# A change to a kernel

A Trainium2 kernel in raw Bass for eight cores. Each change is traced through the code before it is run; then its result is given, and at the end why.

## The inputs

From the reference program:

~~~python
kernel_name = 'mk_macaron_d2_jaxref_r8_dd94d2'
~~~

The reference program's inputs, by name, type and shape, before any split over the cores:

~~~text
L0_attn_x_bld: float32 [16, 512, 128]
L0_attn_Wq: float32 [128, 16, 64]
L0_attn_Wkv_down: float32 [128, 32]
L0_attn_Wk_up: float32 [32, 16, 64]
L0_attn_Wv_up: float32 [32, 16, 64]
L0_attn_Wout: float32 [16, 64, 128]
L0_ffn_gate_w: float32 [128, 8]
L0_ffn_gate_b: float32 [8]
L0_ffn_expert_w: float32 [8, 128, 128]
L0_ffn_expert_b: float32 [8, 128]
L1_attn_w_qkv: float32 [128, 3072]
L1_attn_w_out: float32 [1024, 128]
L1_attn_b_out: float32 [128]
L1_attn_w_th: float32 [16, 16]
L1_ffn_prototypes: float32 [32, 128]
L1_ffn_B: float32 [32, 16, 128]
L1_ffn_A: float32 [32, 128, 16]
L1_ffn_bias: float32 [32, 128]
L1_ffn_temp: float32 []
~~~

## The kernel

This version passes the check below. Parts that the changes do not touch are left out, as marked.

~~~python
import concourse.bass as bass
from concourse import mybir
from contextlib import ExitStack
F32 = mybir.dt.float32
BF16 = mybir.dt.bfloat16
F32R = mybir.dt.float32r
ALU = mybir.AluOpType
ACT = mybir.ActivationFunctionType
AX = mybir.AxisListType
P = 128
CORES = 8
NB, L, D = 16 // CORES, 512, 128
NT = L // P
H, HD = 16, 64
HG = 4
NG = H // HG
NC = H // 2
NE = 8
LD = 32
NPROTO, RANK = 32, 16
# ... lines 21 to 34 left out
        self.sem, self.per = nc.alloc_semaphore(name), per
    def at(self, use, k=None):
        return use * self.per + (self.per if k is None else k)
class Chain(Signal):
    def begin(self, use):
        self.count = use * self.per
    def step(self):
        self.count += 1
        return self.count
class Side:
# ... lines 45 to 47 left out
    def start(self, plan, slots):
        assert not self.plan
        self.plan, self.length, self.slots, self.slot = list(plan), len(plan), slots, 0
# ... lines 51 to 54 left out
    def tick(self, n=1):
        self.slot += n
        self.run_to(max(0, self.length - self.length * self.slot // self.slots))
    def finish(self):
        self.run_to(0)
# ... lines 60 to 119 left out
        self.norm = Norm(nc, sb, m, "moe")
# ... lines 121 to 128 left out
        self.xnT = sb("moe_xnT", [P, L])
# ... lines 130 to 134 left out
        self.parts, self.pairs, self.summed, self.done = s("parts", NT), s("pairs_summed", NT), s("parts_summed", NT), s("x_added", NT)
# ... lines 136 to 140 left out
        nc, m, norm = self.nc, self.m, self.norm
# ... lines 142 to 233 left out
        def tick(use, b, t):
            if t == 1:
                self.norm.pool_rstd(pool, use)
            elif t in (13, 15, 17, 19):
                k = (t - 13) // 2
                q = k % 2
                pool.wait_ge(self.parts.sem, self.parts.at(use, k + 1))
                nc.gpsimd.tensor_tensor(self.sum2[:, q], self.part[:, q, 0:2], self.part[:, q, 2:4], ALU.add).then_inc(self.pairs.sem, 1)
                pool.wait_ge(self.pairs.sem, self.pairs.at(use, k + 1))
                if k >= 2:
                    pool.wait_ge(self.done.sem, self.done.at(use, k - 1))
                nc.gpsimd.tensor_tensor(self.total[:, q], self.sum2[:, q, 0], self.sum2[:, q, 1], ALU.add).then_inc(self.summed.sem, 1)
        return tick
    def tensor(self, pe):
        nc, m, norm = self.nc, self.m, self.norm
# ... lines 249 to 280 left out
class Proto:
# ... lines 282 to 285 left out
        self.norm = Norm(nc, sb, m, "proto")
# ... lines 287 to 296 left out
        self.xnT = sb("proto_xnT", [P, L])
# ... lines 298 to 302 left out
        self.o, self.done = s("up"), s("x_added")
# ... lines 304 to 309 left out
    def vector(self, dve):
        nc, m, norm = self.nc, self.m, self.norm
        d2, eq, key, first, second, small, top, near = self.d2, self.eq, self.key, self.first, self.second, self.small, self.top, self.near
        def smallest(value, onehot, at, done):
# ... lines 314 to 321 left out
            dve.wait_ge(top.sem, top.step())
            nc.vector.tensor_tensor(onehot, key[:, :, :], bc(kmax, 2, NPROTO), ALU.is_equal).then_inc(done.sem, 1)
# ... lines 324 to 329 left out
        def tick(use, b, t):
            if t == 0:
                if use:
                    dve.wait_ge(self.done.sem, self.done.at(use - 1))
# ... lines 334 to 337 left out
            elif t == 6:
                near.begin(use)
                dve.wait_ge(self.cross.sem, self.cross.at(use))
                nc.vector.scalar_tensor_tensor(d2[:, :, :], m.side[1][:, 0:P].rearrange("p (k n) -> p k n", n=NPROTO),
                                               -2.0, bc(m.proto_sq[:, :], 1, NT), ALU.mult, ALU.add).then_inc(near.sem, 1)
                dve.wait_ge(near.sem, near.step())
                dve.wait_ge(self.sq.sem, self.sq.at(use))
                nc.vector.tensor_tensor(d2[:, :, :], d2[:, :, :], bc(self.x2[:, :], 2, NPROTO), ALU.add).then_inc(near.sem, 1)
                dve.wait_ge(near.sem, near.step())
                nc.vector.tensor_scalar(d2[:, :, :], d2[:, :, :], 0.0, None, ALU.max).then_inc(near.sem, 1)
                dve.wait_ge(near.sem, near.step())
            elif t == 7:
                top.begin(use)
                smallest(d2[:, :, :], first[:, :, :], 0, top)
                dve.wait_ge(top.sem, top.step())
                nc.vector.scalar_tensor_tensor(self.rest[:, :, :], first[:, :, :], BIG, d2[:, :, :], ALU.mult, ALU.add).then_inc(top.sem, 1)
                dve.wait_ge(top.sem, top.step())
            elif t == 8:
                smallest(self.rest[:, :, :], second[:, :, :], 2, self.pair_done)
            elif t == 10:
                dve.wait_ge(self.dist_done.sem, self.dist_done.at(use))
                nc.vector.tensor_tensor(small[:, 4, :], self.dist[:, 1, :], self.dist[:, 0, :], ALU.subtract).then_inc(self.gap.sem, 1)
            elif t == 12:
                dve.wait_ge(self.pair_done.sem, self.pair_done.at(use))
                dve.wait_ge(self.e_done.sem, self.e_done.at(use))
                nc.vector.tensor_scalar(small[:, 6, :], small[:, 5, :], 1.0, None, ALU.add).then_inc(top.sem, 1)
                dve.wait_ge(top.sem, top.step())
                nc.vector.reciprocal(small[:, 7, :], small[:, 6, :]).then_inc(top.sem, 1)
                dve.wait_ge(top.sem, top.step())
# ... lines 367 to 369 left out
                dve.wait_ge(top.sem, top.step())
# ... lines 371 to 373 left out
                dve.wait_ge(top.sem, top.step())
                nc.vector.tensor_tensor(self.w[:, :, :], first[:, :, :], second[:, :, :], ALU.add).then_inc(self.w_done.sem, 1)
# ... lines 376 to 378 left out
            elif t == 24:
                dve.wait_ge(self.o.sem, self.o.at(use))
                xb = m.x[:, b * NT:(b + 1) * NT, :]
                nc.vector.tensor_tensor(xb, xb, m.side[0].rearrange("p (k o) -> p k o", o=D), ALU.add).then_inc(self.done.sem, 1)
        return tick
    def scalar(self, act):
        nc, m = self.nc, self.m
        def tick(use, b, t):
# ... lines 387 to 394 left out
            elif t == 11:
                act.wait_ge(self.gap.sem, self.gap.at(use))
                nc.scalar.activation(self.small[:, 5, :], self.small[:, 4, :], ACT.Exp, scale=m.neg_inv_t[:, 0:1]).then_inc(self.e_done.sem, 1)
            elif t == 14:
                act.wait_ge(self.wt_ps.sem, self.wt_ps.at(use))
                nc.scalar.copy(self.wT[:, :], m.side[1][:, 0:P]).then_inc(self.wt_sb.sem, 1)
# ... lines 401 to 408 left out
        def tick(use, b, t):
            if t == 1:
                self.norm.pool_rstd(pool, use)
            elif t == 9:
                pool.wait_ge(self.pair_done.sem, self.pair_done.at(use))
                nc.gpsimd.tensor_tensor(self.dist[:, :, :], self.small[:, 0:3:2, :], m.half[:, :, :], ALU.pow).then_inc(self.dist_done.sem, 1)
        return tick
    def tensor(self, pe):
        nc, m, norm = self.nc, self.m, self.norm
# ... lines 418 to 472 left out
class Fold:
# ... lines 474 to 478 left out
        self.products, self.copied = s("products", 5), s("products_copied", 5)
# ... lines 480 to 484 left out
    def vector(self, dve):
        nc, m = self.nc, self.m
        def tick(use, b, t):
            if t == 0:
                nc.vector.tensor_reduce(m.row_mask[:, :], m.ident[:, :].rearrange("p (g l) -> p l g", l=DL),
                                        AX.X, ALU.add).then_inc(self.mask_done.sem, 1)
                nc.vector.tensor_tensor(m.proto2[:, :], m.protoT[:, :], m.protoT[:, :], ALU.mult).then_inc(self.sq_done.sem, 1)
                dve.wait_ge(self.mask_done.sem, 1)
                nc.vector.tensor_tensor(m.kron[:, :, :], bc(m.th_rows[:, :], 2, DL), bc(m.row_mask[:, :], 1, H),
                                        ALU.mult).then_inc(self.kron_done.sem, 1)
            elif t == 1:
                x, y = m.temp[:, 0:1], m.temp[:, 1:2]
                self.temp.begin(0)
                nc.vector.tensor_scalar(y, x, -1.0, None, ALU.mult).then_inc(self.temp.sem, 1)
                dve.wait_ge(self.temp.sem, self.temp.step())
                nc.vector.tensor_tensor(y, x, y, ALU.max).then_inc(self.temp.sem, 1)
                dve.wait_ge(self.temp.sem, self.temp.step())
                nc.vector.tensor_scalar(y, y, 0.1, -1.0, ALU.max, ALU.mult).then_inc(self.temp.sem, 1)
                dve.wait_ge(self.temp.sem, self.temp.step())
                nc.vector.reciprocal(m.neg_inv_t[:, :], y)
        return tick
    def tensor(self, pe):
        nc, m = self.nc, self.m
        def mix(n):
            if n:
                pe.wait_ge(self.copied.sem, n)
            nc.tensor.matmul(m.side[(n + 1) % 2], m.kron[:, :, :].rearrange("p h l -> p (h l)"),
                             m.rows[:, n * L:(n + 1) * L], start=True, stop=True).then_inc(self.products.sem, 1)
        def tick(use, b, t):
            if t == 1:
                pe.wait_ge(*m.side_free_for_fold)
                pe.wait_ge(self.sq_done.sem, 1)
                nc.tensor.matmul(m.side[0][:, 0:NPROTO], m.ones[:, :], m.proto2[:, :], start=True, stop=True).then_inc(self.products.sem, 1)
                pe.wait_ge(self.kron_done.sem, 1)
                pe.wait_ge(self.rows_in.sem, 16)
                mix(0)
            elif t == 3:
                mix(1)
                mix(2)
            elif t == 5:
                mix(3)
        return tick
    def scalar(self, act):
        nc, m = self.nc, self.m
        def copy_mixed(n):
            act.wait_ge(self.products.sem, n + 2)
            nc.scalar.copy(m.fold_buf[:, n * L:(n + 1) * L], m.side[(n + 1) % 2]).then_inc(self.copied.sem, 1)
        def tick(use, b, t):
            if t == 2:
                act.wait_ge(self.products.sem, 1)
                nc.scalar.copy(m.proto_sq[:, :], m.side[0][:, 0:NPROTO]).then_inc(self.copied.sem, 1)
                act.wait_ge(self.rows_in.sem, 16)
                copy_mixed(0)
            elif t == 4:
                copy_mixed(1)
                copy_mixed(2)
            elif t == 6:
                copy_mixed(3)
# ... lines 543 to 545 left out
    def sync(self, sp):
# ... lines 547 to 549 left out
        sp.dma_start(m.rows[:, :], self.per_g.rearrange("g (l e) o -> (g l) (e o)", l=DL)).then_inc(self.rows_in.sem, 16)
        sp.wait_ge(self.rows_in.sem, 16)
        sp.wait_ge(self.copied.sem, 5)
        sp.dma_start(self.per_h.rearrange("h (l e) o -> (h l) (e o)", l=DL), m.fold_buf[:, :]).then_inc(self.m1_out.sem, 16)
        sp.wait_ge(self.m1_out.sem, 16)
        sp.dma_start(m.M1[:, :, :], self.per_h.rearrange("h d o -> d h o")).then_inc(self.m1_in.sem, 16)
        sp.wait_ge(self.m1_in.sem, 16)
class Latent:
# ... lines 558 to 586 stand in the diff
        self.nmax = sb("latent_nmax", [P, 2, HG])
# ... lines 588 to 594 stand in the diff
        before = sum(1 + (v % NT >= 2) for v in range(u))
        n = (self.unit(u)[1] + 1) * P
# ... lines 597 to 608 stand in the diff
    def by_dve(self, job):
# ... lines 610 to 616 stand in the diff
        return sum(self.by_dve(j) == dve for j in self.turn_jobs[:n])
    def freed(self, job):
        kind, b, n = job
# ... lines 620 to 648 stand in the diff
                dve.wait_ge(self.exp.sem, self.exp.at(u))
                nc.vector.reciprocal(self.rinv[:, u % 4, :], self.rsum[:, u % 4, :]).then_inc(self.inv.sem, 1)
        def copy_back(jobs):
            for job in jobs:
                if self.by_dve(job):
                    _, u, k = job
                    dve.wait_ge(self.turned.sem, self.turn_jobs.index(job) + 1)
                    nc.vector.tensor_copy(self.pT[:, u % 2, k, :], self.bank(job)).then_inc(self.back[True].sem, 1)
        def add(outs):
            for job in outs:
                _, b, qb = job
                dve.wait_ge(self.o.sem, self.o.at(b, qb + 1))
                xq = m.x[:, b * NT + qb, :]
                nc.vector.tensor_tensor(xq, xq, self.bank(job)[:, 0:D], ALU.add).then_inc(self.added.sem, 1)
        dve.wait_ge(m.moe.done.sem, m.moe.done.at(0))
        norm.vector_stats(dve, 0, 0)
# ... lines 665 to 712 stand in the diff
                if not self.by_dve(job):
                    _, u, k = job
# ... lines 715 to 747 stand in the diff
    def pool(self, pool, side):
        nc = self.nc
        def normalise(u):
            if 0 <= u < self.UNITS:
                pool.wait_ge(self.inv.sem, self.inv.at(u))
                for start, end in self.halves(u)[1]:
                    pu = self.p[:, u % 4, :, start:end]
                    nc.gpsimd.tensor_tensor(pu, pu, bc(self.rinv[:, u % 4, :], 2, end - start), ALU.mult).then_inc(self.normed.sem, 1)
        self.norm.pool_rstd(pool, 0)
# ... lines 757 to 768 stand in the diff
        taken = iter(enumerate(self.jobs))
# ... lines 770 to 778 stand in the diff
            for job in jobs:
                _, b, n = job
                bank = take(job)
                pe.wait_ge(norm.out.sem, norm.out.at(b))
                if n == 1:
                    for k in range(NT):
# ... lines 785 to 805 stand in the diff
                bank = take(job)
                pe.wait_ge(self.normed.sem, self.halves(u)[0] + 1 + k // 2)
                for j in range(HG):
# ... lines 809 to 827 stand in the diff
                bank = take(job)
                pe.wait_ge(self.z_sb.sem, self.z_sb.at(u))
                for g in range(NG):
                    last = nc.tensor.matmul(bank[:, 0:D], self.zT[:, b, qb, g, :], m.Wvo0[:, g, :], start=(g == 0), stop=(g == NG - 1))
                last.then_inc(self.o.sem, 1)
# ... lines 833 to 857 stand in the diff
class Local:
    NBK, WB = L // P, P // QW
    NPJ = H + NG
    SLOTS1 = 12 * (NBK - 1)
    SLOTS0 = NPJ // 2 + NG + SLOTS1
    def __init__(self, nc, m):
        self.nc, self.m = nc, m
        s = lambda name, per=1: Signal(nc, "local_" + name, per)
        self.scores, self.mx, self.exp, self.inv = s("scores", H), s("row_maxima", H), s("probabilities", H), s("row_sums_inverted", H)
        self.normed, self.turned = s("probabilities_normed", H), s("probabilities_transposed", H)
        self.back_act, self.back_dve = s("pT_copied_act", H // 2), s("pT_copied_dve", H // 2)
        self.proj, self.proj_act, self.proj_dve = s("projections", self.NPJ), s("projections_copied_act", self.NPJ // 2), s("projections_copied_dve", self.NPJ // 2)
        self.keys = s("windows_copied")
# ... lines 871 to 873 left out
    def allocate(self, sb):
        self.norm = Norm(self.nc, sb, self.m, "local")
        self.xnT = sb("local_xnT", [P, 2, QW + L])
        self.kwin = sb("kwin", [P, 2, NW, KW])
        self.xwin = sb("xwin", [KW, 2, NW, D])
        self.qT = sb("local_qT", [P, H, L])
        self.p = sb("local_p", [P, 2, H, KW])
        self.pT = sb("local_pT", [KW, 2, H, P])
        self.zT = sb("local_zT", [P, H, L])
        self.ot = sb("local_ot", [P, L])
        self.nmax = sb("local_nmax", [P, 2, H])
        self.rsum = sb("local_rsum", [P, 2, H])
        self.rinv = sb("local_rinv", [P, 2, H])
        self.psS, self.psP, self.psZ = self.m.main[0:2], self.m.main[2:4], self.m.main[4:6]
    def xnT_of(self, b):
        return self.xnT[:, b % 2, QW - 1:QW - 1 + L]
    def copy_projection(self, copy, b, n):
        if n < H:
            return copy(self.qT[:, n, :], self.psZ[n % 2][:, :])
        w = (n - H) * self.WB
        return copy(self.xwin[:, b % 2, w:w + self.WB, :], self.psZ[n % 2][0:KW, :].rearrange("k (w d) -> k w d", d=D))
    def pool(self, pool, side):
        nc = self.nc
        def normalise(b, bk, ticks):
            for g in range(NG):
# ... lines 899 to 901 left out
                pool.wait_ge(self.inv.sem, self.inv.at(b, bk * NG + g + 1))
# ... lines 903 to 917 left out
    def vector(self, dve, side):
        nc, m, norm = self.nc, self.m, self.norm
        def windows(b):
            dve.wait_ge(norm.out.sem, norm.out.at(b))
            xnT, kwin = self.xnT[:, b % 2], self.kwin[:, b % 2]
            nc.vector.tensor_copy(kwin[:, :, 0:QW], xnT[:, 0:L].rearrange("p (w k) -> p w k", k=QW))
            nc.vector.tensor_copy(kwin[:, :, QW:2 * QW], xnT[:, QW:QW + L].rearrange("p (w k) -> p w k", k=QW))
            nc.vector.tensor_copy(kwin[:, :, 2 * QW:KW], bc(xnT[:, QW - 1:QW], 1, NW)).then_inc(self.keys.sem, 1)
        def projection(b, n):
            dve.wait_ge(self.proj.sem, self.proj.at(b, n + 1))
            self.copy_projection(nc.vector.tensor_copy, b, n).then_inc(self.proj_dve.sem, 1)
            side.tick()
        def maximum(b, u):
            bk, g = divmod(u, NG)
            dve.wait_ge(self.scores.sem, self.scores.at(b, u + 1))
            nc.vector.tensor_reduce(self.nmax[:, bk % 2, g * HG:(g + 1) * HG],
                                    self.psS[u % 2][:, 0:HG * KW].rearrange("p (h k) -> p h k", k=KW),
                                    AX.X, ALU.max, negate=True).then_inc(self.mx.sem, 1)
        def invert(b, u):
            bk, g = divmod(u, NG)
            dve.wait_ge(self.exp.sem, self.exp.at(b, u + 1))
            hs = slice(g * HG, (g + 1) * HG)
            nc.vector.reciprocal(self.rinv[:, bk % 2, hs], self.rsum[:, bk % 2, hs]).then_inc(self.inv.sem, 1)
        def copy_z(b, n):
            dve.wait_ge(self.z.sem, self.z.at(b, n + 1))
            nc.vector.tensor_copy(self.zT[:, :, n * QW:(n + 1) * QW], self.psZ[1][:, :].rearrange("p (h q) -> p h q", q=QW)).then_inc(self.z_dve.sem, 1)
        def copy_back(b, u):
            bk, g = divmod(u, NG)
            dve.wait_ge(self.turned.sem, self.turned.at(b, u + 1))
            nc.vector.tensor_copy(self.pT[:, bk % 2, g * HG:(g + 1) * HG, :],
                                  self.psP[1][0:KW, :].rearrange("k (h q) -> k h q", q=P)).then_inc(self.back_dve.sem, 1)
        nc.vector.memset(self.xnT[:, :, :], 0.0).then_inc(self.cleared.sem, 1)
        dve.wait_ge(m.proto.done.sem, m.proto.done.at(0))
# ... lines 951 to 963 left out
        for b in range(NB):
# ... lines 965 to 992 left out
            if more:
                side.finish()
                dve.wait_ge(m.proto.done.sem, m.proto.done.at(b + 1))
# ... lines 996 to 1019 left out
            nc.vector.tensor_tensor(xb, xb, self.psZ[1].rearrange("p (k o) -> p k o", o=D), ALU.add).then_inc(self.added.sem, 1)
# ... lines 1021 to 1023 left out
    def scalar(self, act, side):
        nc, m, norm = self.nc, self.m, self.norm
        def projection(b, n):
            act.wait_ge(self.proj.sem, self.proj.at(b, n + 1))
            self.copy_projection(nc.scalar.copy, b, n).then_inc(self.proj_act.sem, 1)
            side.tick()
        def exponents(b, u):
            bk, g = divmod(u, NG)
            act.wait_ge(self.mx.sem, self.mx.at(b, u + 1))
# ... lines 1033 to 1036 left out
            last.then_inc(self.exp.sem, 1)
        def copy_z(b, n):
            act.wait_ge(self.z.sem, self.z.at(b, n + 1))
            nc.scalar.copy(self.zT[:, :, n * QW:(n + 1) * QW], self.psZ[0][:, :].rearrange("p (h q) -> p h q", q=QW)).then_inc(self.z_act.sem, 1)
        def copy_back(b, u):
            bk, g = divmod(u, NG)
            act.wait_ge(self.turned.sem, self.turned.at(b, u + 1))
            nc.scalar.copy(self.pT[:, bk % 2, g * HG:(g + 1) * HG, :],
                           self.psP[0][0:KW, :].rearrange("k (h q) -> k h q", q=P)).then_inc(self.back_act.sem, 1)
# ... lines 1046 to 1054 left out
        for b in range(NB):
# ... lines 1056 to 1091 left out
            nc.scalar.activation(self.ot[:, 1:L], self.psZ[1][:, 0:L - 1], ACT.Identity, bias=m.b_out[:, 0:1]).then_inc(self.o_sb.sem, 1)
# ... lines 1093 to 1097 left out
    def tensor(self, pe, side):
        nc, m, norm = self.nc, self.m, self.norm
        def project(b, n):
            if n >= 2:
                copied = (self.proj_act, self.proj_dve)[n % 2]
                pe.wait_ge(copied.sem, copied.at(b, n // 2))
            if n < H:
                last = nc.tensor.matmul(self.psZ[n % 2][:, :], m.Wqk1[:, n, :], self.xnT[:, b % 2, QW:QW + L], start=True, stop=True)
            else:
                if n == H:
                    pe.wait_ge(self.keys.sem, self.keys.at(b))
                for j in range(self.WB):
                    last = nc.tensor.transpose(self.psZ[n % 2][0:KW, j * D:(j + 1) * D],
                                               self.kwin[:, b % 2, (n - H) * self.WB + j, :], m.ident[:, :])
            last.then_inc(self.proj.sem, 1)
            if n % 2:
                side.tick()
        def score(b, u):
            bk, g = divmod(u, NG)
            if b or u >= 2:
                pe.wait_ge(self.exp.sem, self.exp.at(b, u - 1))
            out = self.psS[u % 2]
            nc.tensor.matmul(out[:, 0:HG * KW], m.identb[:, :],
                             m.window[:, min(bk, 1), :, :].rearrange("p h k -> p (h k)"),
                             start=True, stop=False, skip_group_check=True)
            for i in range(HG):
                for j in range(self.WB):
                    q = bk * P + j * QW
                    last = nc.tensor.matmul(out[j * QW:(j + 1) * QW, i * KW:(i + 1) * KW],
                                            self.qT[:, g * HG + i, q:q + QW], self.kwin[:, b % 2, bk * self.WB + j, :],
                                            start=False, stop=(i == HG - 1), skip_group_check=True)
            last.then_inc(self.scores.sem, 1)
        def turn(b, u):
            bk, g = divmod(u, NG)
            if u >= 2:
                back = (self.back_act, self.back_dve)[u % 2]
# ... lines 1134 to 1139 left out
        def attend(b, n):
            bk, j = divmod(n, self.WB)
            if j == 0:
                pe.wait_ge(self.back_act.sem, self.back_act.at(b, (bk + 1) * NG // 2))
                pe.wait_ge(self.back_dve.sem, self.back_dve.at(b, (bk + 1) * NG // 2))
            if n < 2:
                copied = (self.proj_act, self.proj_dve)[n]
                pe.wait_ge(copied.sem, copied.at(b))
                if n == 1 and b:
                    pe.wait_ge(self.added.sem, self.added.at(b - 1))
            elif n in (12, 13) and b + 1 < NB:
                copied = (self.proj_act, self.proj_dve)[n % 2]
                pe.wait_ge(copied.sem, copied.at(b + 1))
            else:
                copied = (self.z_act, self.z_dve)[n % 2]
                pe.wait_ge(copied.sem, copied.at(b, n // 2))
# ... lines 1156 to 1168 left out
        for b in range(NB):
# ... lines 1170 to 1220 left out
            nc.tensor.matmul(self.psZ[0][:, 0:2], m.M_first[:, :], self.xnT[:, b % 2, QW - 1:QW + 1], start=True, stop=True).then_inc(self.first.sem, 1)
# ... lines 1222 to 1235 left out
def prepare(nc, m, a, sb, side_of):
    sem = lambda name: nc.alloc_semaphore("prep_" + name)
    cleared, filled, ident_ready = sem("cleared"), sem("filled"), sem("ident_ready")
    causal_ready, rows_cleared, window_steps, masks_ready = sem("masks_causal"), sem("masks_cleared"), sem("window_steps"), sem("masks_ready")
    made, copied = sem("made"), sem("copied")
# ... lines 1241 to 1255 left out
    causal = sb("causal32", [P, P])
    window = sb("window32", [P, 2, HG, KW])
    back = sb("rank_int", [P, NPROTO], mybir.dt.int32)
# ... lines 1259 to 1293 left out
    banks, moe_ticks = m.main, len(m.first_side)
    halves = [(s, q) for s in range(2) for q in (0, 4)]
    with nc.Block() as block:
        @block.sync
        def _(sp):
            x_view = lambda b: a["x_in"][b].rearrange("(k p) d -> p k d", p=P)
            sp.dma_start(m.x[:, 0:NT, :], x_view(0)).then_inc(m.x_loaded[0], 16)
            for dst, src in first_loads:
                sp.dma_start(dst, src).then_inc(first_loaded, 16)
            for dst, src in latent_loads:
                sp.dma_start(dst, src).then_inc(latent_loaded, 16)
            for dst, src in proto_loads:
                sp.dma_start(dst, src).then_inc(proto_loaded, 16)
# ... lines 1307 to 1311 left out
            for dst, src in local_loads:
                sp.dma_start(dst, src).then_inc(local_loaded, 16)
# ... lines 1314 to 1319 left out
        def _(pool):
# ... lines 1321 to 1331 left out
            nc.gpsimd.memset(causal[:, :], 0.0).then_inc(rows_cleared, 1)
            nc.gpsimd.memset(window[:, :, :, :], 0.0).then_inc(rows_cleared, 1)
            nc.gpsimd.iota(back[:, :], pattern=[[-1, NPROTO]], base=NPROTO, channel_multiplier=0).then_inc(rows_cleared, 1)
# ... lines 1335 to 1351 left out
            nc.gpsimd.tensor_copy(m.causal[:, :], causal[:, :]).then_inc(masks_ready, 1)
            nc.gpsimd.tensor_copy(m.window[:, :, :, :], window[:, :, :, :]).then_inc(masks_ready, 1)
            nc.gpsimd.tensor_copy(m.identb[:, :], m.ident[:, :]).then_inc(masks_ready, 1)
            nc.gpsimd.tensor_copy(m.rank_back[:, :], back[:, :]).then_inc(masks_ready, 1)
            side.finish()
        @block.vector
        def _(dve):
# ... lines 1359 to 1362 left out
            side.finish()
        @block.scalar
        def _(act):
# ... lines 1366 to 1368 left out
            def next_bank():
                nonlocal count
                act.wait_ge(made, count + 1)
                count += 1
                return banks[(count - 1) % len(banks)]
            def copy_transposes(groups):
                for dst, srcs, _ in groups:
                    rows = sum(x.shape[0] for x in srcs)
                    src = next_bank()[:, 0:rows]
                    if len(dst.shape) == 3:
                        src = src.rearrange("p (c n) -> p c n", c=len(srcs))
# ... lines 1380 to 1391 stand in the diff
                for j in (s, s + 2):
                    rows = slice(j * LD, (j + 1) * LD)
                    last = nc.scalar.copy(m.Wvo0[rows, :, :], bank[rows, :].rearrange("p (g o) -> p g o", o=D))
                last.then_inc(copied, 1)
                side.tick()
            copy_transposes(transposes[first_local:])
            Wqk1 = m.Wqk1[:, :, :].rearrange("p (c s) n -> p c s n", s=2)
            for s, q in halves:
                nc.scalar.mul(Wqk1[:, q:q + 4, s, :], next_bank().rearrange("p (c n) -> p c n", c=4), HD ** -0.5).then_inc(copied, 1)
                side.tick()
            per_g = m.fold_buf[:, :].rearrange("p (c s o) -> p c s o", s=2, o=D)
            for s, q in halves:
                nc.scalar.copy(per_g[:, q:q + 4, s, :], next_bank().rearrange("p (c o) -> p c o", c=4)).then_inc(copied, 1)
                side.tick()
            nc.scalar.copy(m.M_first[:, :], next_bank()[:, 0:D]).then_inc(copied, 1)
            side.finish()
        @block.tensor
        def _(pe):
# ... lines 1410 to 1412 left out
            def next_bank():
                nonlocal count
                if count >= len(banks):
                    pe.wait_ge(copied, count - len(banks) + 1)
                count += 1
                return banks[(count - 1) % len(banks)]
            def transpose(groups):
                for _, srcs, loaded in groups:
                    pe.wait_ge(*loaded)
                    bank, rows = next_bank(), srcs[0].shape[0]
# ... lines 1423 to 1428 left out
            pe.wait_ge(copied, n_latent)
# ... lines 1430 to 1444 left out
            pe.wait_ge(copied, len(transposes) + 4)
# ... lines 1446 to 1457 left out
            bank = next_bank()
            for c in range(NC):
                last = nc.tensor.matmul(bank[:, 0:D], T1[:, 2, c, :], wo1[:, c, :], start=(c == 0), stop=(c == NC - 1))
            last.then_inc(made, 1)
            side.finish()
def program(nc, x_in, Wq0, Wkv_down, Wk_up, Wv_up, Wout0, gate_w, gate_b, expert_w, expert_b,
# ... lines 1464 to 1466 left out
    ctx = ExitStack()
    with ctx:
        class m:
            pass
        def allocator(stack):
            return lambda name, shape, dt=F32: stack.enter_context(nc.sbuf_tensor(name, shape, dt))
        sb = allocator(ctx)
        m.x = sb("x_res", [P, NB * NT, D])
# ... lines 1475 to 1482 left out
        m.rank_back = sb("rank_back", [P, NPROTO])
        m.protoT = sb("protoT", [P, NPROTO])
        m.proto_sq = sb("proto_sq", [P, NPROTO])
        m.proto_b = sb("proto_b", [P, NT, D])
        m.temp = sb("temp", [P, 2])
# ... lines 1488 to 1494 stand in the diff
        m.M1 = sb("M1", [P, H, D])
        m.M_first = sb("M_first", [P, D])
        m.b_out = sb("b_out", [P, 1])
# ... lines 1498 to 1504 stand in the diff
        fold, latent, local = Fold(nc, sb, m), Latent(nc, m), Local(nc, m)
        m.x_for_moe = [(m.x_loaded[0], 16), (m.x_loaded[1], 16), (latent.added.sem, latent.added.at(0)), (latent.added.sem, latent.added.at(1))]
        m.x_for_proto = [(moe.done.sem, moe.done.at(2)), (moe.done.sem, moe.done.at(3)),
                         (local.added.sem, local.added.at(0)), (local.added.sem, local.added.at(1))]
        m.side_free_for_fold = (moe.done.sem, moe.done.at(1))
        m.side_free_for_moe = {2: (fold.copied.sem, 5)}
# ... lines 1511 to 1523 stand in the diff
        m.side_steps = side_steps
        def side_of(engine, eng):
            programs = {"vector": lambda x: x.vector(eng), "scalar": lambda x: x.scalar(eng),
                        "pool": lambda x: x.pool(eng), "tensor": lambda x: x.tensor(eng)}[engine]
            return Side({"moe": programs(moe), "proto": programs(proto), "fold": programs(fold)})
        with ExitStack() as fold_stack:
            fsb = allocator(fold_stack)
            m.ones = fsb("ones", [P, P])
            m.fold_buf = fsb("fold_buf", [P, H * D])
            m.rows = fsb("rows", [P, H * D])
            m.th_rows = fsb("th_rows", [P, H])
            m.row_mask = fsb("row_mask", [P, DL])
            m.kron = fsb("kron", [P, H, DL])
            m.proto2 = fsb("proto2", [P, NPROTO])
            with ExitStack() as stack:
                prepare(nc, m, inputs, allocator(stack), side_of)
            nc.all_engine_barrier()
            with ExitStack() as stack:
                latent.allocate(allocator(stack))
                with nc.Block() as block:
                    @block.sync
                    def _(sp):
                        fold.sync(sp)
                    @block.gpsimd
                    def _(pool):
                        side = side_of("pool", pool)
                        side.start(beside_latent0, latent.PROLOGUE + 4 * FIRST_STEPS)
                        latent.pool(pool, side)
                    @block.vector
                    def _(dve):
# ... lines 1554 to 1557 left out
                    def _(act):
# ... lines 1559 to 1562 left out
                    def _(pe):
# ... lines 1564 to 1567 left out
        with ExitStack() as stack:
            local.allocate(allocator(stack))
            with nc.Block() as block:
                @block.sync
                def _(sp):
                    for b in range(NB):
                        sp.wait_ge(proto.done.sem, proto.done.at(2 + b))
                        sp.dma_start(out[b].rearrange("(k p) d -> p k d", p=P), m.x[:, b * NT:(b + 1) * NT, :]).then_inc(stored, 16)
                    sp.wait_ge(stored, 16 * NB)
                @block.gpsimd
                def _(pool):
# ... lines 1579 to 1582 left out
                def _(dve):
# ... lines 1584 to 1587 left out
                def _(act):
# ... lines 1589 to 1592 left out
                def _(pe):
# ... lines 1594 to 1620 left out
~~~

## The check

Each version is built for the chip and then run in the instruction-level simulator with its race detector on. The run must end, and the outputs must be finite and agree with the reference within bounds. A version can fail by a data race, a semaphore race, a deadlock, NaN or inf, wrong values, a read of memory that it has not written, or a refusal by the build. The simulator fills memory that was never written with NaN and refuses most reads of bytes that still belong to an earlier tile.

## Change 1, to the kernel above

~~~diff
--- before.py
+++ after.py
@@ -558,29 +558,29 @@
     NU = NT * NG
     UNITS = NB * NU
     STEPS = UNITS + 5
-    NPJ = H + 2
-    NORM_STEP = 9
-    PROLOGUE = 5 + 2 + HG
+    NPJ = NG + 2
+    NORM_STEP = 10
+    PROLOGUE = 5 + 3
+    PAIRS = HG // 2
     def __init__(self, nc, m):
         self.nc, self.m = nc, m
         s = lambda name, per=1: Signal(nc, "latent_" + name, per)
-        self.proj, self.high, self.low = s("projections", self.NPJ), s("high_parts", self.NPJ - 1), s("projections_done", self.NPJ)
-        self.scores, self.mx, self.exp = s("scores", HG), s("row_maxima", HG), s("probabilities", HG)
+        self.proj, self.keys, self.values, self.queries = s("projections", self.NPJ), s("keys_copied"), s("values_copied"), s("queries_copied", NG)
+        self.scores, self.mx, self.exp = s("scores", HG), s("row_maxima", self.PAIRS), s("probabilities", HG)
         self.inv, self.normed, self.turned = s("row_sums_inverted"), s("probabilities_normed"), s("probabilities_transposed")
         self.back = {True: s("pT_copied_dve"), False: s("pT_copied_act")}
         self.z, self.z_sb, self.o, self.added = s("z"), s("z_copied"), s("attended", NT), s("x_added", NT)
-        self.jobs = [("norm", 0, 0)] + [("proj", 0, n) for n in range(2 + HG)]
+        self.jobs = [("norm", 0, 0)] + [("proj", 0, n) for n in range(3)]
         for step in range(self.STEPS):
-            turns, projections = self.turns(step - 2), self.projections(step)
-            self.jobs += turns[:2] + projections[:1] + turns[2:] + projections[1:] + self.outs(step - 4)
-            if step == self.NORM_STEP + 2:
+            self.jobs += self.attends(step - 3) + self.turns(step - 2) + self.projections(step) + self.outs(step - 4)
+            if step == self.NORM_STEP + 1:
                 self.jobs.append(("norm", 1, 0))
         self.turn_jobs = [j for j in self.jobs if j[0] == "turn"]
     def allocate(self, sb):
         self.norm = Norm(self.nc, sb, self.m, "latent")
         self.xnT = sb("latent_xnT", [P, NB, L])
-        self.qS = sb("q_stack", [P, 2 * HG, L], F32R)
-        self.latS = sb("latent_stack", [P, NB, L], F32R)
+        self.q = sb("latent_q", [P, NB, NG, L])
+        self.kT = sb("latent_kT", [P, NB, L])
         self.lat = sb("lat", [P, NB, NT, LD])
         self.p = sb("latent_p", [P, 4, HG, L])
         self.pT = sb("latent_pT", [P, 2, NT, L])
@@ -588,7 +588,7 @@
         self.rsum = sb("latent_rsum", [P, 4, HG])
         self.rinv = sb("latent_rinv", [P, 4, HG])
         self.zT = sb("latent_zT", [P, NB, NT, NG, P])
-        self.psS, self.psJ, self.psZ = self.m.main[0:2], self.m.main[2:5], self.m.main[5][:, 0:P]
+        self.psS, self.psJ = self.m.psum[:, 0:HG, :], self.m.main[HG:HG + 2]
     def unit(self, u):
         return u // self.NU, u % NT, u % self.NU // NT
     def halves(self, u):
@@ -597,12 +597,14 @@
         return before, [(0, n)] if n <= 2 * P else [(0, 2 * P), (2 * P, n)]
     def turns(self, u):
         return [("turn", u, k) for k in range(self.unit(u)[1] + 1)] if 0 <= u < self.UNITS else []
+    def attends(self, u):
+        return [("attend", u, 0)] if 0 <= u < self.UNITS else []
     def projections(self, step):
         group, i = step // NT + 1, step % NT
         if step >= self.UNITS - NT:
             return []
         b, g = divmod(group, NG)
-        jobs = ([[0], [1, 2], [3], [4, 5]] if g == 0 else [[2 + g * HG + j] for j in range(HG)])[i]
+        jobs = ([[0], [1], [2], []] if g == 0 else [[2 + g], [], [], []])[i]
         return [("proj", b, n) for n in jobs]
     def outs(self, u):
         return [("out", self.unit(u)[0], self.unit(u)[1])] if 0 <= u < self.UNITS and self.unit(u)[2] == NG - 1 else []
@@ -610,7 +612,7 @@
         qb, k = self.unit(job[1])[1], job[2]
         return (qb == 3 and k in (1, 3)) or (qb == 2 and k == 1)
     def bank(self, job):
-        return self.psJ[self.jobs.index(job) % 3]
+        return self.psJ[self.jobs.index(job) % 2]
     def turned_through(self, u):
         return sum(j[1] <= u for j in self.turn_jobs)
     def copies(self, dve, n):
@@ -620,29 +622,27 @@
         if kind == "turn":
             dve = self.by_dve(job)
             return self.back[dve].sem, self.copies(dve, self.turn_jobs.index(job) + 1)
+        if kind == "attend":
+            return self.z_sb.sem, self.z_sb.at(b)
         if kind == "proj":
-            return self.low.sem, self.low.at(b, n + 1)
+            return ((self.keys.sem, self.keys.at(b)) if n == 0 else (self.values.sem, self.values.at(b)) if n == 1
+                    else (self.queries.sem, self.queries.at(b, n - 1)))
         if kind == "out":
             return self.added.sem, self.added.at(b, n + 1)
         return self.norm.out.sem, self.norm.out.at(b)
     def vector(self, dve, side):
         nc, m, norm = self.nc, self.m, self.norm
-        def lower(b, n):
-            bank = self.bank(("proj", b, n))
-            if n == 1:
-                dve.wait_ge(self.proj.sem, self.proj.at(b, n + 1))
-                nc.vector.tensor_copy(self.lat[:, b, :, :], bank[:, 0:NT * LD].rearrange("p (k c) -> p k c", c=LD)).then_inc(self.low.sem, 1)
-                return
-            dve.wait_ge(self.high.sem, self.high.at(b, max(n, 1)))
-            stack, rows = (self.qS[:, (n - 2) % (2 * HG), :], [(2 * LD, 4 * LD)]) if n else (self.latS[:, b, :], [(LD, 2 * LD), (3 * LD, P)])
-            for r0, r1 in rows:
-                last = nc.vector.tensor_tensor(stack[r0:r1], bank[r0:r1, :], stack[r0:r1].bitcast(F32), ALU.subtract)
-            last.then_inc(self.low.sem, 1)
-        def maximum(u, j):
+        def copy_values(jobs):
+            for job in jobs:
+                _, b, n = job
+                if n == 1:
+                    dve.wait_ge(self.proj.sem, self.proj.at(b, n + 1))
+                    nc.vector.tensor_copy(self.lat[:, b, :, :], self.bank(job)[:, 0:NT * LD].rearrange("p (k c) -> p k c", c=LD)).then_inc(self.values.sem, 1)
+        def maximum(u, i):
             if u >= self.UNITS:
                 return
-            dve.wait_ge(self.scores.sem, self.scores.at(u, j + 1))
-            nc.vector.tensor_reduce(self.nmax[:, u % 2, j:j + 1], self.psS[(u * HG + j) % 2][:, 0:(self.unit(u)[1] + 1) * P],
+            dve.wait_ge(self.scores.sem, self.scores.at(u, 2 * i + 2))
+            nc.vector.tensor_reduce(self.nmax[:, u % 2, 2 * i:2 * i + 2], self.psS[:, 2 * i:2 * i + 2, 0:(self.unit(u)[1] + 1) * P],
                                     AX.X, ALU.max, negate=True).then_inc(self.mx.sem, 1)
         def invert(u):
             if 0 <= u < self.UNITS:
@@ -665,48 +665,45 @@
         side.tick(2)
         norm.vector_apply(dve, 0, 0)
         side.tick(3)
-        for n in range(2 + HG):
-            lower(0, n)
+        for n in range(3):
+            copy_values([("proj", 0, n)])
             side.tick()
         for s in range(self.STEPS):
             m.side_steps(side, s)
+            copy_back(self.turns(s - 2)[:2])
             maximum(s, 0)
+            side.tick()
+            maximum(s, 1)
             add(self.outs(s - 5))
-            invert(s - 1)
-            side.tick()
-            maximum(s, 1)
-            copy_back(self.turns(s - 2)[:2])
-            side.tick()
-            maximum(s, 2)
-            side.tick()
-            maximum(s, 3)
-            for _, b, n in self.projections(s)[:1]:
-                lower(b, n)
+            side.tick()
             copy_back(self.turns(s - 2)[2:])
-            for _, b, n in self.projections(s)[1:]:
-                lower(b, n)
+            copy_values(self.projections(s))
+            side.tick()
             if s == self.NORM_STEP:
                 dve.wait_ge(m.moe.done.sem, m.moe.done.at(1))
                 norm.vector_stats(dve, 1, 1)
-            if s == self.NORM_STEP + 1:
                 norm.vector_apply(dve, 1, 1)
             side.tick()
+            invert(s)
         side.finish()
     def scalar(self, act, side):
         nc, norm = self.nc, self.norm
-        def raise_(b, n):
-            if n != 1:
-                act.wait_ge(self.proj.sem, self.proj.at(b, n + 1))
-                nc.scalar.copy(self.qS[:, (n - 2) % (2 * HG), :] if n else self.latS[:, b, :],
-                               self.bank(("proj", b, n))).then_inc(self.high.sem, 1)
+        def copy_projection(jobs):
+            for job in jobs:
+                _, b, n = job
+                if n != 1:
+                    act.wait_ge(self.proj.sem, self.proj.at(b, n + 1))
+                    dst, done = (self.q[:, b, n - 2, :], self.queries) if n else (self.kT[:, b, :], self.keys)
+                    nc.scalar.copy(dst, self.bank(job)).then_inc(done.sem, 1)
         def exponent(u, j):
             if u >= self.UNITS:
                 return
             n = (self.unit(u)[1] + 1) * P
             if u >= 4 and j == 0:
                 act.wait_ge(self.turned.sem, self.turned_through(u - 4))
-            act.wait_ge(self.mx.sem, self.mx.at(u, j + 1))
-            nc.scalar.activation(self.p[:, u % 4, j, 0:n], self.psS[(u * HG + j) % 2][:, 0:n], ACT.Exp,
+            if j % 2 == 0:
+                act.wait_ge(self.mx.sem, self.mx.at(u, j // 2 + 1))
+            nc.scalar.activation(self.p[:, u % 4, j, 0:n], self.psS[:, j, 0:n], ACT.Exp,
                                  bias=self.nmax[:, u % 2, j:j + 1], accum_out=self.rsum[:, u % 4, j:j + 1]).then_inc(self.exp.sem, 1)
         def copy_back(jobs):
             for job in jobs:
@@ -715,33 +712,30 @@
                     act.wait_ge(self.turned.sem, self.turn_jobs.index(job) + 1)
                     nc.scalar.copy(self.pT[:, u % 2, k, :], self.bank(job)).then_inc(self.back[False].sem, 1)
         def copy_z(u):
-            if 0 <= u < self.UNITS:
+            for job in self.attends(u):
                 b, qb, g = self.unit(u)
                 act.wait_ge(self.z.sem, self.z.at(u))
-                nc.scalar.copy(self.zT[:, b, qb, g, :], self.psZ).then_inc(self.z_sb.sem, 1)
+                nc.scalar.copy(self.zT[:, b, qb, g, :], self.bank(job)[:, 0:P]).then_inc(self.z_sb.sem, 1)
         side.tick(2)
         norm.scalar(act, 0, self.bank(("norm", 0, 0)), self.xnT[:, 0, :])
         side.tick(3)
-        for n in range(2 + HG):
-            raise_(0, n)
+        for n in range(3):
+            copy_projection([("proj", 0, n)])
             side.tick()
         for s in range(self.STEPS):
             self.m.side_steps(side, s)
+            copy_z(s - 3)
+            copy_back(self.turns(s - 2)[:2])
             exponent(s, 0)
-            copy_back(self.turns(s - 2)[:2])
             side.tick()
             exponent(s, 1)
-            copy_z(s - 3)
             side.tick()
             exponent(s, 2)
-            for _, b, n in self.projections(s)[:1]:
-                raise_(b, n)
+            copy_back(self.turns(s - 2)[2:])
             side.tick()
             exponent(s, 3)
-            copy_back(self.turns(s - 2)[2:])
-            for _, b, n in self.projections(s)[1:]:
-                raise_(b, n)
-            if s == self.NORM_STEP + 2:
+            copy_projection(self.projections(s))
+            if s == self.NORM_STEP + 1:
                 norm.scalar(act, 1, self.bank(("norm", 1, 0)), self.xnT[:, 1, :])
             side.tick()
         side.finish()
@@ -757,12 +751,11 @@
         side.tick(self.PROLOGUE)
         for s in range(self.STEPS):
             self.m.side_steps(side, s)
-            side.tick()
             normalise(s - 1)
             side.tick(2)
-            if s == self.NORM_STEP + 1:
+            if s == self.NORM_STEP:
                 self.norm.pool_rstd(pool, 1)
-            side.tick()
+            side.tick(2)
         side.finish()
     def tensor(self, pe, side):
         nc, m, norm = self.nc, self.m, self.norm
@@ -770,9 +763,9 @@
         def take(job):
             n, planned = next(taken)
             assert planned == job, (planned, job)
-            if n >= 3:
-                pe.wait_ge(*self.freed(self.jobs[n - 3]))
-            return self.psJ[n % 3]
+            if n >= 2:
+                pe.wait_ge(*self.freed(self.jobs[n - 2]))
+            return self.psJ[n % 2]
         def turn_norm(b):
             norm.tensor(pe, b, take(("norm", b, 0)))
         def project(jobs):
@@ -785,21 +778,23 @@
                         last = nc.tensor.matmul(bank[:, k * LD:(k + 1) * LD], self.xnT[:, b, k * P:(k + 1) * P],
                                                 m.Wdown[:, 0:LD], start=True, stop=True)
                 else:
-                    last = nc.tensor.matmul(bank, m.Wqk0[:, n - 2, :] if n else m.Wdown[:, :], self.xnT[:, b, :], start=True, stop=True)
+                    last = nc.tensor.matmul(bank, m.Wqk0[:, (n - 2) * P:(n - 1) * P] if n else m.Wdown[:, :], self.xnT[:, b, :], start=True, stop=True)
                 last.then_inc(self.proj.sem, 1)
-        def score(u, j):
+        def score(u):
             if u >= self.UNITS:
                 return
             b, qb, g = self.unit(u)
-            n, i = (qb + 1) * P, u * HG + j
-            bank = self.psS[i % 2]
+            n = (qb + 1) * P
             if qb == 0:
-                pe.wait_ge(self.low.sem, self.low.at(b, 2 + g * HG + j + 1))
-            if i >= 2:
-                pe.wait_ge(self.exp.sem, i - 1)
-            nc.tensor.matmul(bank[:, 0:n], self.qS[:, i // (NT * HG) % 2 * HG + j, qb * P:(qb + 1) * P], self.latS[:, b, 0:n],
-                             start=True, stop=False)
-            nc.tensor.matmul(bank[:, qb * P:n], m.identb[:, :], m.causal[:, :], start=False, stop=True).then_inc(self.scores.sem, 1)
+                pe.wait_ge(self.keys.sem, self.keys.at(b))
+                pe.wait_ge(self.queries.sem, self.queries.at(b, g + 1))
+            if u:
+                pe.wait_ge(self.exp.sem, self.exp.at(u - 1))
+            for j in range(HG):
+                c = slice(j * LD, (j + 1) * LD)
+                nc.tensor.matmul(self.psS[:, j, 0:n], self.q[c, b, g, qb * P:(qb + 1) * P], self.kT[c, b, 0:n], start=True, stop=False)
+            for j in range(HG):
+                nc.tensor.matmul(self.psS[:, j, qb * P:n], m.identb[:, :], m.causal[:, :], start=False, stop=True).then_inc(self.scores.sem, 1)
         def turn(jobs):
             for job in jobs:
                 _, u, k = job
@@ -809,19 +804,19 @@
                     last = nc.tensor.transpose(bank[:, j * P:(j + 1) * P], self.p[:, u % 4, j, k * P:(k + 1) * P], m.ident[:, :])
                 last.then_inc(self.turned.sem, 1)
         def attend(u):
-            if not 0 <= u < self.UNITS:
-                return
-            b, qb, _ = self.unit(u)
-            for dve in (True, False):
-                if self.copies(dve, self.turned_through(u)):
-                    pe.wait_ge(self.back[dve].sem, self.copies(dve, self.turned_through(u)))
-            if u:
-                pe.wait_ge(self.z_sb.sem, self.z_sb.at(u - 1))
-            for k in range(qb + 1):
-                for j in range(HG):
-                    last = nc.tensor.matmul(self.psZ[j * LD:(j + 1) * LD, :], self.lat[:, b, k, :],
-                                            self.pT[:, u % 2, k, j * P:(j + 1) * P], start=(k == 0), stop=(k == qb))
-            last.then_inc(self.z.sem, 1)
+            for job in self.attends(u):
+                b, qb, _ = self.unit(u)
+                bank = take(job)
+                for dve in (True, False):
+                    if self.copies(dve, self.turned_through(u)):
+                        pe.wait_ge(self.back[dve].sem, self.copies(dve, self.turned_through(u)))
+                if u < NT:
+                    pe.wait_ge(self.values.sem, self.values.at(b))
+                for k in range(qb + 1):
+                    for j in range(HG):
+                        last = nc.tensor.matmul(bank[j * LD:(j + 1) * LD, 0:P], self.lat[:, b, k, :],
+                                                self.pT[:, u % 2, k, j * P:(j + 1) * P], start=(k == 0), stop=(k == qb))
+                last.then_inc(self.z.sem, 1)
         def project_out(u):
             for job in self.outs(u):
                 _, b, qb = job
@@ -833,25 +828,20 @@
         side.tick(2)
         turn_norm(0)
         side.tick(3)
-        for job in self.jobs[1:3 + HG]:
+        for job in self.jobs[1:4]:
             project([job])
             side.tick()
         for s in range(self.STEPS):
             m.side_steps(side, s)
-            score(s, 0)
+            attend(s - 3)
             turn(self.turns(s - 2)[:2])
-            side.tick()
-            score(s, 1)
-            attend(s - 3)
-            side.tick()
-            score(s, 2)
-            project(self.projections(s)[:1])
-            side.tick()
-            score(s, 3)
+            score(s)
+            side.tick(2)
             turn(self.turns(s - 2)[2:])
-            project(self.projections(s)[1:])
+            side.tick()
+            project(self.projections(s))
             project_out(s - 4)
-            if s == self.NORM_STEP + 2:
+            if s == self.NORM_STEP + 1:
                 turn_norm(1)
             side.tick()
         side.finish()
@@ -1380,12 +1370,9 @@
                     nc.scalar.copy(dst, src).then_inc(copied, 1)
                     side.tick()
             copy_transposes(transposes[:first_local])
-            Wqk0 = m.Wqk0[:, :, :].rearrange("p (c s) (r n) -> p c s r n", s=2, n=LD)
+            Wqk0 = m.Wqk0[:, :].rearrange("p (c s n) -> p c s n", s=2, n=LD)
             for s in range(2):
-                bank = next_bank()
-                for r in range(HG):
-                    last = nc.scalar.mul(Wqk0[:, :, s, r, :], bank[:, 0:NC * LD].rearrange("p (c n) -> p c n", c=NC), HD ** -0.5)
-                last.then_inc(copied, 1)
+                nc.scalar.mul(Wqk0[:, :, s, :], next_bank()[:, 0:NC * LD].rearrange("p (c n) -> p c n", c=NC), HD ** -0.5).then_inc(copied, 1)
                 side.tick()
             for s in range(2):
                 bank = next_bank()
@@ -1488,7 +1475,7 @@
         m.neg_inv_t = sb("neg_inv_t", [P, 1])
         m.BT = sb("BT", [P, NR // P, P])
         m.AT = sb("AT", [P, NR // P, D])
-        m.Wqk0 = sb("Wqk0", [P, H, HG * LD])
+        m.Wqk0 = sb("Wqk0", [P, H * LD])
         m.Wvo0 = sb("Wvo0", [P, H // HG, D])
         m.Wdown = sb("Wdown", [P, HG * LD])
         m.Wqk1 = sb("Wqk1", [P, H, D])
@@ -1498,7 +1485,8 @@
         m.identb = sb("identb", [P, P], BF16)
         m.causal = sb("causal", [P, P], BF16)
         m.window = sb("window", [P, 2, HG, KW], BF16)
-        banks = [ctx.enter_context(nc.psum_tensor(f"bank{i}", [P, L], F32))[:, :] for i in range(8)]
+        m.psum = ctx.enter_context(nc.psum_tensor("bank", [P, 8, L], F32))
+        banks = [m.psum[:, i, :] for i in range(8)]
         m.main, m.side = banks[0:6], banks[6:8]
         m.x_loaded = [nc.alloc_semaphore(f"x{b}_loaded") for b in range(NB)]
         m.moe, m.proto = moe, proto = Moe(nc, sb, m), Proto(nc, sb, m)
@@ -1511,13 +1499,17 @@
         def ticks(name, stage, use, b):
             return [(name, use, b, t) for t in range(stage.TICKS)]
         m.first_side = ticks("moe", moe, 0, 0)
-        beside_latent0 = ticks("moe", moe, 1, 1) + ticks("fold", fold, 0, 0)
+        beside_latent0 = ticks("moe", moe, 1, 1)
+        beside_latent01 = ticks("fold", fold, 0, 0)
         beside_latent1 = ticks("moe", moe, 2, 0) + ticks("proto", proto, 0, 0)
         beside_local0 = ticks("moe", moe, 3, 1) + ticks("proto", proto, 1, 1)
         m.after_local = [ticks("proto", proto, 2 + b, b) for b in range(NB)]
         SWITCH = latent.NU + 5
         FIRST_STEPS = latent.NORM_STEP
         def side_steps(side, s):
+            if s == FIRST_STEPS:
+                side.finish()
+                side.start(beside_latent01, 4 * (SWITCH - FIRST_STEPS))
             if s == SWITCH:
                 side.finish()
                 side.start(beside_latent1, 4 * (latent.STEPS - SWITCH))
~~~

### Trace

1. The diff, hunk by hunk.
   - Latent constants and `__init__`: `NPJ` 18 to 6, `NORM_STEP` 9 to 10, `PROLOGUE` 8, `PAIRS` 2. Semaphores `keys`, `values`, `queries` replace `high` and `low`, and `mx` counts 2 per unit. The job list gains "attend" jobs in a new order.
   - `allocate`: `q` [P,2,4,512] and `kT` [P,2,512] replace the F32R stacks. `psS` is banks 0-3 and `psJ` is banks 4-5, two instead of three. `psZ` is gone.
   - `attends`, `projections`, `bank` (index mod 2), `freed`: new cases for attend and proj.
   - `vector`: maxima over pairs. Each step is now copy_back[:2], maximum 0, maximum 1, add, copy_back[2:], copy_values, norm, invert(s).
   - `scalar`: copy_projection, then a new step order with copy_z first.
   - `pool`: ticks move, and rstd runs at `NORM_STEP`.
   - `tensor`: `take` waits for job n-2. `score` makes four K=32 matmuls and four mask matmuls. `attend` takes a job bank.
   - `prepare`: Wqk0 is written unreplicated as [P, 512].
   - `program`: one PSUM tensor [P,8,512], and fold moves to its own side segment from step 10.

2. Operands and shapes. `Wqk0` viewed as "p (c s n)" puts head 2c+s at column 32·head, so `(n - 2) * P:(n - 1) * P` covers heads 4g..4g+3. Projection row 32j of group g is then head 4g+j. `Wdown` is [P, 4·32], and `kT[c, b]` reads one 32-row block of its product. Do the row slices 0/32/64/96 match legal tile rows? The Trainium skill's TensorE page allows those four starts, and both operands use the same `c`. Each j writes its own bank, so concurrent row tiles do not share one. The mask matmul follows on the full array in the same bank. The skill says matmuls start and end in program order, and its row-tile warning covers different row tiles of one tiling mode. No fault is shown.

3. PSUM size: 8·512·4 = 16384 bytes per partition, exactly the whole memory. SBUF: `q` is 16 KiB and `kT` 4 KiB, the same as the old stacks (8·2 KiB and 4 KiB). `Wqk0` drops from 8 KiB to 2 KiB. No growth.

4. Score banks. Could DVE and ACT meet in one bank? `maximum(u, 0)` waits `scores.at(u, 2)` and reads banks 0-1, while PE may still be writing banks 2-3. ACT reads banks 0-1 after `mx.at(u, 1)`, while DVE is on banks 2-3. PE rewrites after `exp.at(u - 1)` = 4u, all four exponents. Closed.

5. New reads. `kT` and `q` are waited on at qb == 0 by `keys.at(b)` and `queries.at(b, g + 1)`. `lat` is waited on only when `u < NT`, which is b = 0. Does attend(16), b = 1, read `lat[:, 1]` unordered? Job ("proj", 1, 1) is taken at step 13. The job two later waits `freed` on it, which is `values.at(1)`, long before attend(16) at step 19. Closed by `take`.

6. Reuse of `p` and `pT`. exponent(4) waits for the turns of unit 0. `pT[:, u % 2]` is rewritten after turn(u) at PE step u+2, behind attend(u-2) at step u+1 on the in-order PE. `rinv` slot u%4 is rewritten only after exponent(u+4), which waits for turn(u), which waited for its normalisation. Closed.

7. Job order. The list per step is attends(s-3), turns(s-2), projections(s), outs(s-4), and norm at step 11. PE takes attend, turn[:2], turn[2:], project, out, norm. The assert holds. The prologue is norm plus three projections, matching `jobs[1:4]`.

8. Early steps, for circular waits through the two banks. At step 5, attends(2) is followed by turn(3, 0..3).
   - turn k=1 waits on attend(2), that is `z_sb`. ACT runs `copy_z(s - 3)` first in its step.
   - turn k=2 waits on k=0, copied by ACT before exponent 0.
   - turn k=3 waits on k=1, copied by DVE first in its step.
   
   All three are available. Normalisation of unit 3 needs `inv` from the end of DVE step 3. No cycle.

9. Norm of batch 1, step 10. DVE finishes its side work, does stats and waits in apply for the pool. Pool step 10 runs normalise(9), whose `inv` DVE gave at the end of step 9, then rstd. The norm job at step 11 is released by `norm.out`, raised by ACT in step 11. The job two later is turn(10, 0) at step 12. No cycle is visible; the Norm bodies are left out.

10. Out jobs, first at step 16. outs(12): unit(12) = (0, 0, 3), so g = 3 and the job is ("out", 0, 0). The list at step 16 is attend 13, turn(14, 0..2), proj(1, 3), out(0, 0). At step 17 come attend 14, turn(15, 0), turn(15, 1) and more. Who frees the bank of out(0, 0)? `return self.added.sem, self.added.at(b, n + 1)`, value 1. In PE step 17:
    - attend(14) takes a bank after proj(1, 3) is freed (`queries`, ACT step 16), so it proceeds.
    - turn(15, 0) is exactly two jobs after out(0, 0), so `pe.wait_ge(*self.freed(self.jobs[n - 2]))` waits for `added` ≥ 1.
    - score(17) comes after the first two turns.

11. Where does DVE raise `added`? Only in `add`, through `add(self.outs(s - 5))`. For outs(12) that is s = 17. Step 17 on DVE begins with `copy_back(self.turns(s - 2)[:2])`, turns(15). `by_dve` is true for qb = 3, k = 1, so DVE waits `turned` for turn(15, 1). PE issues turn(15, 1) only after turn(15, 0), which is held by `added`.

12. Can anything break the ring? DVE step 16 calls add(outs(11)), and unit 11 has g = 2, so it is empty. The side programs run elsewhere and do not raise latent `added`. Even without the k = 1 copy, `maximum(s, 0)` precedes `add` and waits for score(17), which PE issues behind the same turn. Two independent cycles therefore hold DVE. The ring depends on no timing.

13. Remaining places. ACT copy_z(14) can finish, then its copy of turn(15, 0) waits too. Pool and SP have nothing that raises `added`. Fold's side segment starts at step 10 on every engine with a side program, using the same constant, and leads to no earlier failure on the printed lines. The one-tensor PSUM keeps each `banks[i]` as a [P, 512] view, so the other users are unchanged.

14. Weighing. Banks, scores, projections and new buffers close. The out bank does not: at step 17, PE turn(15, 0) waits for `added` ≥ 1, while DVE waits for turn(15, 1), and then score(17), before it can add. This is certain on every schedule and no earlier fault was found, so the forecast is a deadlock.

Verdict before the run: it deadlocks (chance of passing: 3 in 100).

### Result

The version deadlocked.

~~~text
DeadlockException: Deadlock detected!
simulate(): machine quiescent with 5 timeline(s) still parked — deadlock:
  Core 0: DVE waits for PE, PE waits for DVE.
  Core 0: DVE is stuck at I-1015 (EventSemaphore, just before kernel.py:656): latent_probabilities_transposed (Sem173) is 36 and must be >= 38. PE I-2505 (Matmult, kernel.py:804) would add 1, but comes 5 instructions after I-2500, where PE is stuck; 43 more instructions would add to it.
  Core 0: PE is stuck at I-2500 (EventSemaphore, just before kernel.py:804): latent_x_added (Sem179) is 0 and must be >= 1. DVE I-1022 (TensorTensor, kernel.py:662) would add 1, but comes 7 instructions after I-1015, where DVE is stuck; 7 more instructions would add to it.
  Core 0: PL is stuck at I-673 (EventSemaphore, just before kernel.py:749): latent_row_sums_inverted (Sem171) is 17 and must be >= 18. DVE I-1026 (Reciprocal, kernel.py:650) would add 1, but comes 11 instructions after I-1015, where DVE is stuck; 14 more instructions would add to it.
  Core 0: SP is stuck at I-594 (EventSemaphore, just before kernel.py:553): fold_products_copied (Sem158) is 2 and must be >= 5. ACT I-1590 (TensorCopy, kernel.py:531) would add 1, but comes 12 instructions after I-1578, where ACT is stuck; 2 more instructions would add to it.
  Core 0: ACT is stuck at I-1578 (EventSemaphore, just before kernel.py:713): latent_probabilities_transposed (Sem173) is 36 and must be >= 37. PE I-2505 (Matmult, kernel.py:804) would add 1, but comes 5 instructions after I-2500, where PE is stuck; 43 more instructions would add to it.
~~~

## Trying a fix

Steps 10 to 12 found it: PE waits for latent_x_added ≥ 1 before turn(15, 0), while DVE needs latent_probabilities_transposed ≥ 38, at 36, before its `add`. The add has to precede both `copy_back` and `maximum(s, 0)`, so it belongs first in the step.

~~~diff
--- before.py
+++ after.py
@@ -671,9 +671,9 @@
         for s in range(self.STEPS):
             m.side_steps(side, s)
+            add(self.outs(s - 5))
             copy_back(self.turns(s - 2)[:2])
             maximum(s, 0)
             side.tick()
             maximum(s, 1)
-            add(self.outs(s - 5))
             side.tick()
             copy_back(self.turns(s - 2)[2:])
~~~

At steps 17 to 20 and 33 to 36 DVE now adds first, and PE issued that out job at the end of its previous step, so nothing of the current step is needed. The other neighbours in the two banks are freed by ACT copies or earlier DVE copies. No count changes. The remaining risk is a fault behind step 17, in side work on left-out lines or in the last steps; none is visible. Chance of passing: 88 in 100.

The patched version passed the check.

The pass confirms that the ring is gone and that nothing behind step 17 fails the check; the patched version was not run on a chip. The patch cures the fault with one move. It gives up only the freedom of the first `copy_back`, both maxima and the side tick between them to run on DVE before the add. By the printed code the end of the previous DVE step, with `self.outs(s - 4)`, would serve too; no run tested it.

## Why change 1 failed

The deciding rule is the code's own bank wait, `pe.wait_ge(*self.freed(self.jobs[n - 2]))`: a job's bank must be released by work that its engine reaches without anything PE issues behind that wait.

Before the change `add` also stood after `maximum(s, 0)`. There it came before `copy_back`, three banks put the wait on `added` at the third job after out(0, 0), and `score(17, 0)` came before that wait.

A chip would hang too (not run): the Trainium skill's page on debugging hangs names unsatisfiable semaphore waits, and its PSUM page says VectorE queues are strict FIFO.

The trace in hindsight. The forecast was right, and steps 10 and 11 decided it. Recounted, units 0 to 14 make 30 + 1 + 2 + 3 = 36 turns, so the waits are 38 for DVE, 37 for ACT and 1 for PE, as reported.

Step 12 is false in "The side programs run elsewhere": `side.tick()` issues them on the same engines' queues. They still raise no latent `added`, so its finding stands. The second ring that it names, through `maximum(s, 0)`, is removed by the same move in the patched version.

Step 9 rested partly on left-out Norm bodies. The run got past that norm, so the result settles that it does not hang. The patched version's pass settles, for the checker, the row slices, the buffers and the fold timing.

To carry over. When a shared bank ring shrinks, or the order of the jobs in it or of the work on an engine that frees its banks changes, take each job and check that the freeing engine reaches that release before it waits for any work that the producer issues behind the bank wait.
